# A change to a kernel

A Trainium2 kernel in Tile for eight cores. Each change is traced through the code before it is run; then its result is given, and at the end why.

## The inputs

From the reference program:

~~~python
kernel_name = 'mk_xattn_seq_d1_seqx_r4_0fcf36'
~~~

The reference program's inputs, by name, type and shape, before any split over the cores:

~~~text
x: bfloat16 [16, 256, 512]
ctx_2048: bfloat16 [16, 256, 512]
L0_xattn_Wq: bfloat16 [256, 256]
L0_xattn_Wk: bfloat16 [256, 256]
L0_xattn_Wv: bfloat16 [256, 256]
L0_xattn_Wo: bfloat16 [256, 256]
L0_xattn_ln_q_g: bfloat16 [256]
L0_xattn_ln_q_b: bfloat16 [256]
L0_xattn_ln_kv_g: bfloat16 [256]
L0_xattn_ln_kv_b: bfloat16 [256]
L0_xattn_ffn_ln_g: bfloat16 [256]
L0_xattn_ffn_ln_b: bfloat16 [256]
L0_xattn_W1: bfloat16 [256, 512]
L0_xattn_b1: bfloat16 [512]
L0_xattn_W2: bfloat16 [512, 256]
L0_xattn_b2: bfloat16 [256]
~~~

## The kernel

This version passes the check below.

~~~python
import math
import numpy as np
import ml_dtypes
import concourse.bass as bass
import concourse.tile as tile
from concourse import mybir
from concourse.libnrt import get_dma_mask_from_physical, logical_to_physical_core_id
BF = mybir.dt.bfloat16
F32 = mybir.dt.float32
I32 = mybir.dt.int32
ALU = mybir.AluOpType
ACT = mybir.ActivationFunctionType
AX = mybir.AxisListType
ET = mybir.EngineType
C, T, H, DH, NB = 256, 512, 16, 16, 2
EPS = 1e-5
SAFE_QK2 = 57600.0
def input_shard_spec():
    ax = ("core_a", "core_b", "hbm")
    return {"x": (ax, None, None), "ctx_2048": (ax, None, None)}
def _consts():
    pos = np.arange(T, dtype=np.float64)[:, None]
    div = np.exp(np.arange(0, C, 2, dtype=np.float64) * (-math.log(10000.0) / C))
    ang = pos * div
    pe = np.zeros((T, C))
    pe[:, 0::2] = np.sin(ang)
    pe[:, 1::2] = np.cos(ang)
    pe = pe.T.reshape(2, 128, T).transpose(1, 0, 2).reshape(128, 2 * T)
    ident = np.eye(128)
    mean = np.full((128, 128), 1.0 / C)
    ones = np.ones((128, 128))
    blk = np.zeros((128, 8))
    blk[np.arange(128), np.arange(128) // 16] = 1.0
    small = np.concatenate([ident, mean, ones, blk], axis=1)
    return pe.astype(ml_dtypes.bfloat16), small.astype(ml_dtypes.bfloat16), blk.astype(np.float32)
def kernel(tc: tile.TileContext, ins: dict, outs: list) -> None:
    nc = tc.nc
    W = {k.replace("L0_xattn_", ""): v for k, v in ins.items()}
    x_d, c_d, out_d = ins["x"], ins["ctx_2048"], outs[0]
    pe_np, small_np, mask_np = _consts()
    pe_d, small_d = nc.inline_tensor(pe_np, name="pe_tab"), nc.inline_tensor(small_np, name="small_tab")
    mask_d = nc.inline_tensor(mask_np, name="mask_tab")
    from contextlib import ExitStack
    with ExitStack() as es:
        pool = lambda name, bufs, **k: es.enter_context(tc.tile_pool(name=name, bufs=bufs, **k))
        cst = pool("cst", 1)
        wk = pool("wk", 2)
        pp = pool("pp", 10)
        psS = pool("psS", 3, space=bass.MemoryType.PSUM)
        psV = pool("psV", 1, space=bass.MemoryType.PSUM)
        psM = pool("psM", 1, space=bass.MemoryType.PSUM)
        pieces = [(0, 0, T), (1, 0, 256), (1, 256, 256)]
        land = [cst.tile([128, 8, 2 * n], BF, name=f"land{i}") for i, (_, _, n) in enumerate(pieces)]
        cc = es.enter_context(
            tc.collective(replica_groups=[list(range(8))], shared_outs=[l[:] for l in land], sems=3)
        )
        es.enter_context(tc.manual_schedule(engines={ET.Activation, ET.DVE, ET.PE, ET.Pool}))
        mm = nc.tensor.matmul
        V, G, A = nc.vector, nc.gpsimd, nc.scalar
        xr = [cst.tile([128, 2, T], BF, name=f"xr{b}") for b in range(NB)]
        cr = [cst.tile([128, 2, T], BF, name=f"cr{b}") for b in range(NB)]
        pe = cst.tile([128, 2, T], BF, name="pe")
        small = cst.tile([128, 392], BF, name="small")
        mask = cst.tile([128, 8], F32, name="mask")
        wqkv = cst.tile([128, 2, 3, C], BF, name="wqkv")
        vec = {}
        view = lambda d, b: d[b].rearrange("(k p) t -> p k t", p=128)
        ldw = lambda eng, i, n: eng.dma_start(out=wqkv[:, :, i, :], in_=W[n].rearrange("(k p) c -> p k c", p=128))
        def ldv(eng, n):
            k = 4 if n == "b1" else 2
            vec[n] = cst.tile([128, k], BF, name="v_" + n)
            eng.dma_start(out=vec[n][:], in_=W[n].rearrange("(k p) -> p k", p=128))
        nc.sync.dma_start(out=xr[0][:], in_=view(x_d, 0))
        A.dma_start(out=pe[:], in_=pe_d[:].rearrange("p (k t) -> p k t", k=2))
        nc.sync.dma_start(out=small[:], in_=small_d[:])
        A.dma_start(out=cr[0][:], in_=view(c_d, 0))
        ldw(nc.sync, 0, "Wq")
        ldv(A, "ln_q_g")
        ldw(nc.sync, 1, "Wk")
        for n in ("ln_kv_g", "ln_q_b"):
            ldv(G, n)
        G.dma_start(out=mask[:], in_=mask_d[:])
        ldw(nc.sync, 2, "Wv")
        nc.sync.dma_start(out=cr[1][:], in_=view(c_d, 1))
        nc.sync.dma_start(out=xr[1][:], in_=view(x_d, 1))
        wo = cst.tile([128, 2, C], BF, name="wo")
        w1 = cst.tile([128, 2, 2 * C], BF, name="w1")
        w2 = cst.tile([128, 4, C], BF, name="w2")
        A.preload_act_table_set("natural_log_exp_and_others")
        ident, meanm, ones, blk = (small[:, 0:128], small[:, 128:256], small[:, 256:384], small[:, 384:392])
        QM = [cst.tile([128, H, T], BF, name=f"QM{b}") for b in range(NB)]
        KA = [[cst.tile([128, T], BF, name=f"KA{b}{e}") for e in range(2)] for b in range(NB)]
        KB = [[cst.tile([128, T], BF, name=f"KB{b}{e}") for e in range(2)] for b in range(NB)]
        VA = [cst.tile([128, 4, H, 17], BF, name=f"VA{b}") for b in range(NB)]
        neghalf = cst.tile([128, 4], F32, name="neghalf")
        zero = cst.tile([128, T], BF, name="zero")
        V.memset(zero[:], 0.0)
        V.memset(neghalf[:], -0.5)
        V.memset(QM[0][:, 4:8, :], 0.0)
        for b in range(NB):
            G.memset(VA[b][:, :, :, 16:17], 1.0)
            for e in range(2):
                V.memset(KB[b][e][0:64, :], 1.0)
        zb = lambda n: zero[:].unsqueeze(1).to_broadcast([128, n, T])
        nc.sync.dma_start(out=QM[0][:, 8:16, :], in_=zb(8))
        nc.sync.dma_start(out=QM[1][:], in_=zb(16))
        nc.sync.dma_start(out=wo[:], in_=W["Wo"].rearrange("(k p) c -> p k c", p=128))
        nc.sync.dma_start(out=w1[:], in_=W["W1"].rearrange("(k p) c -> p k c", p=128))
        nc.sync.dma_start(out=w2[:], in_=W["W2"].rearrange("(k p) c -> p k c", p=128))
        for n in ("ln_kv_b", "ffn_ln_g", "ffn_ln_b", "b1", "b2"):
            ldv(G, n)
        def misc(shape, dt=F32, big=False):
            if big:
                return psS.tile(shape, dt, name="S")
            return psM.tile(shape, dt, name="M")
        wc = cst.tile([128, 2, 3, C], BF, name="wc")
        w1c = cst.tile([128, 2, 2 * C], BF, name="w1c")
        bq = cst.tile([128, 2], F32, name="bq")
        b1f = cst.tile([128, 4], F32, name="b1f")
        b2f = cst.tile([128, 2], F32, name="b2f")
        gf = cst.tile([128, 2], F32, name="gf")
        bqf = cst.tile([128, 2], F32, name="bqf")
        bvc = cst.tile([128, 2], BF, name="bvc")
        gkf = cst.tile([128, 2], F32, name="gkf")
        def matvec(ps, w, v, n):
            for m in range(n):
                for k in range(2):
                    mm(ps[:, m : m + 1], w[:, k, m * 128 : m * 128 + 128], v[:, k : k + 1], start=k == 0, stop=k == 1)
        def prep_w1():
            wg = wk.tile([128, 2, 2 * C], BF, name="wg1", bufs=1)
            for k in range(2):
                V.tensor_scalar(wg[:, k, :], w1[:, k], vec["ffn_ln_g"][:, k : k + 1], None, ALU.mult)
            yield
            ps = misc([128, T])
            for k in range(2):
                mm(ps[:], meanm, wg[:, k, :], start=k == 0, stop=k == 1)
            for k in range(2):
                V.tensor_tensor(w1c[:, k], wg[:, k, :], ps[:], ALU.subtract)
            yield
        def prep_bias():
            ps = misc([128, 8])
            matvec(ps[:, 0:2], wqkv[:, :, 2, :], vec["ln_kv_b"], 2)
            matvec(ps[:, 2:6], w1, vec["ffn_ln_b"], 4)
            V.tensor_copy(bvc[:], ps[:, 0:2])
            V.tensor_tensor(b1f[:], ps[:, 2:6], vec["b1"][:], ALU.add)
            V.tensor_copy(b2f[:], vec["b2"][:])
            yield
            ps = misc([128, 2])
            matvec(ps, wo, bvc, 2)
            V.tensor_tensor(bqf[:], ps[:], vec["ln_q_b"][:], ALU.add)
            yield
        def stat_mm(ps, xp, sq, n):
            for i, src in enumerate((xp, sq)):
                for t in range(n // 128):
                    for k in range(2):
                        mm(ps[:, i, t : t + 1], src[:, k, t * 128 : t * 128 + 128], meanm[:, 0:1], start=k == 0, stop=k == 1)
        def rstd(ps, n, act=False):
            nt = n // 128
            st = wk.tile([128, 2, 4], F32, name="st", bufs=4)
            V.tensor_copy(st[:, :, :nt], ps[:, :, :nt])
            nm2 = wk.tile([128, 4], F32, name="nm2")
            V.scalar_tensor_tensor(nm2[:, :nt], st[:, 0, :nt], -1.0, st[:, 0, :nt], ALU.mult, ALU.mult)
            ve = wk.tile([128, 4], F32, name="ve")
            V.scalar_tensor_tensor(ve[:, :nt], st[:, 1, :nt], EPS, nm2[:, :nt], ALU.add, ALU.add)
            rs = wk.tile([128, 4], F32, name="rs", bufs=4)
            if act:
                ln = wk.tile([128, 4], F32, name="ln")
                A.activation(ln[:, :nt], ve[:, :nt], ACT.Ln)
                A.activation(rs[:, :nt], ln[:, :nt], ACT.Exp, scale=-0.5)
            else:
                G.tensor_tensor(rs[:, :nt], ve[:, :nt], neghalf[:, :nt], ALU.pow)
            return st, rs
        def diag(col, n):
            dg = wk.tile([128, T], BF, name="dg")
            for t in range(n // 128):
                V.tensor_scalar(dg[:, t * 128 : t * 128 + 128], ident, col[:, t : t + 1], None, ALU.mult)
            return dg
        def proj(ps, i, e, src):
            for k in range(2):
                mm(ps, wc[:, k, i, e * 128 : e * 128 + 128], src[:, k, :], start=k == 0, stop=k == 1)
        rq = [cst.tile([128, 2, T], BF, name=f"rq{b}") for b in range(NB)]
        bcs = [cst.tile([128, 3, T], BF, name=f"bcs{b}") for b in range(NB)]
        qcs = [cst.tile([128, 2, T], BF, name=f"qc{b}") for b in range(NB)]
        cp = [cst.tile([128, 2, T], BF, name=f"cp{b}") for b in range(NB)]
        xp = [cst.tile([128, 2, T], BF, name=f"xp{b}") for b in range(NB)]
        prod = cst.tile([1, 2], F32, name="prod")
        flag = cst.tile([1, 1], I32, name="flag")
        st_x, rs_x, rs_c = {}, {}, {}
        def k_done(b, e):
            G.tensor_copy(KB[b][e][64:128, :], KA[b][e][64:128, :])
        def q_mask(b, e, qt, j, E=V):
            E.tensor_scalar(QM[b][:, 8 * e + j, :], qt, bq[:, e : e + 1], mask[:, j : j + 1], ALU.add, ALU.mult)
        def q_done(b, e, qt, js):
            V.tensor_scalar(qcs[b][:, e, :], qt, bq[:, e : e + 1], None, ALU.add)
            for j in js:
                nc.sync.dma_start(out=QM[b][16 * j : 16 * j + 16, 8 * e + j, :], in_=qcs[b][16 * j : 16 * j + 16, e, :])
        def job_k(b, e):
            ps = misc([128, T])
            proj(ps[:], 1, e, cp[b])
            V.tensor_tensor(KA[b][e][:], ps[:], bcs[b][:, 0, :], ALU.mult)
            k_done(b, e)
        def job_q(b, e):
            ps = misc([128, T])
            proj(ps[:], 0, e, xp[b])
            qt = wk.tile([128, T], BF, name="qt")
            V.tensor_tensor(qt[:], ps[:], bcs[b][:, 1, :], ALU.mult)
            q_done(b, e, qt[:], range(8))
        def job_v(b, tt):
            ps = misc([128, 2, C])
            for t in range(2):
                kt = tt * 2 + t
                for k in range(2):
                    mm(ps[:, t, :], cp[b][:, k, kt * 128 : kt * 128 + 128], wc[:, k, 2, :], start=k == 0, stop=k == 1)
            for t in range(2):
                kt = tt * 2 + t
                V.tensor_scalar(
                    VA[b][:, kt, :, 0:16], ps[:, t, :].rearrange("p (h d) -> p h d", h=H), rs_c[b][:, kt : kt + 1], None, ALU.mult
                )
        def job_bc(b, i, col):
            dg = diag(col, T)
            yield
            ps = misc([128, T])
            mm(ps[:], ones, dg[:], start=True, stop=True)
            V.tensor_copy(bcs[b][:, i, :], ps[:])
            yield
        def job_mr(b):
            mr = wk.tile([128, 4], F32, name="mr")
            V.tensor_tensor(mr[:], st_x[b][:, 0, :], rs_x[b][:], ALU.mult)
            yield from job_bc(b, 2, mr)
        def job_res(b):
            for k in range(2):
                G.tensor_tensor(rq[b][:, k, :], xp[b][:, k, :], bcs[b][:, 1, :], ALU.mult)
                G.tensor_tensor(rq[b][:, k, :], rq[b][:, k, :], bcs[b][:, 2, :], ALU.subtract)
            yield
            yield
            yield
            yield
            yield
            for k in range(2):
                V.tensor_scalar(rq[b][:, k, :], rq[b][:, k, :], gf[:, k : k + 1], bqf[:, k : k + 1], ALU.mult, ALU.add)
            yield
        sqq = {}
        def job_sq(b):
            sqq[b] = wk.tile([128, 2, 2, T], BF, name="sqq", bufs=1)
            E = V if b else G
            for e in range(2):
                E.tensor_tensor(sqq[b][:, 1, e], KA[b][e][:], KA[b][e][:], ALU.mult)
            E.tensor_tensor(sqq[b][:, 0], qcs[b][:], qcs[b][:], ALU.mult)
        def job_check(b):
            ps = misc([128, 2, 4, 2, 8])
            for i in range(2):
                for t in range(4):
                    for e in range(2):
                        mm(ps[:, i, t, e, :], sqq[b][:, i, e, t * 128 : t * 128 + 128], blk, start=True, stop=True)
            mx = wk.tile([128, 2], BF, name="mx")
            V.tensor_reduce(mx[:], ps[:].rearrange("p i t h e -> p i (t h e)"), AX.X, ALU.max)
            yield
            ps = misc([1, 2, 128])
            for i in range(2):
                mm(ps[:, i, :], mx[:, i : i + 1], ident, start=True, stop=True)
            m2 = wk.tile([1, 2], F32, name="m2")
            V.tensor_reduce(m2[:], ps[:], AX.X, ALU.max)
            V.tensor_tensor(prod[:, b : b + 1], m2[:, 0:1], m2[:, 1:2], ALU.mult)
            if b:
                mxp = wk.tile([1, 1], F32, name="mxp")
                V.tensor_reduce(mxp[:], prod[:], AX.X, ALU.max)
                V.tensor_scalar(flag[:], mxp[:], SAFE_QK2, None, ALU.is_gt)
            yield
        sq = [wk.tile([128, 2, T], BF, name="sq") for _ in range(2)]
        wg = wk.tile([128, 2, 3, C], BF, name="wg0", bufs=1)
        pa = psS.tile([128, 2, T], F32, name="S")
        pb = psS.tile([128, 2, T], F32, name="S")
        pc = psS.tile([128, 2, T], F32, name="S")
        qraw = wk.tile([128, T], BF, name="qraw", bufs=1)
        kraw = wk.tile([128, T], BF, name="kraw", bufs=1)
        def wgain(i, g, eng):
            for k in range(2):
                if eng == "act":
                    A.activation(wg[:, k, i, :], wqkv[:, k, i, :], ACT.Copy, scale=g[:, k : k + 1])
                else:
                    V.tensor_scalar(wg[:, k, i, :], wqkv[:, k, i, :], g[:, k : k + 1], None, ALU.mult)
        def wcentre(i, ps, part):
            for k in range(2):
                if part == 0:
                    mm(ps, meanm, wg[:, k, i, :], start=k == 0, stop=k == 1)
                else:
                    V.tensor_tensor(wc[:, k, i, :], wg[:, k, i, :], ps, ALU.subtract)
        pw = psV.tile([128, T], F32, name="pv")
        def warm(n):
            for _ in range(n):
                mm(pw[:], zero[:, 0:128], zero[:], start=True, stop=True)
        def diag2(col):
            dg = wk.tile([128, T], BF, name="dg")
            for t in range(4):
                o = dg[:, t * 128 : t * 128 + 128]
                if t < 2:
                    V.tensor_scalar(o, ident, col[:, t : t + 1], None, ALU.mult)
                else:
                    A.activation(o, ident, ACT.Copy, scale=col[:, t : t + 1])
            return dg
        warm(10)
        for k in range(2):
            V.tensor_tensor(xp[0][:, k], xr[0][:, k], pe[:, k], ALU.add)
        A.activation(sq[0][:, 0], xp[0][:, 0], ACT.Square)
        V.tensor_tensor(sq[0][:, 1], xp[0][:, 1], xp[0][:, 1], ALU.mult)
        for k in range(2):
            V.tensor_tensor(cp[0][:, k], cr[0][:, k], pe[:, k], ALU.add)
            A.activation(sq[1][:, k], cp[0][:, k], ACT.Square)
        V.tensor_copy(gkf[:], vec["ln_kv_g"][:])
        wgain(0, vec["ln_q_g"], "dve")
        pst = psM.tile([128, 2, 2, 4], F32, name="M")
        stat_mm(pst[:, 0], xp[0], sq[0], T)
        wcentre(0, pa[:, 0, 0:C], 0)
        warm(1)
        stat_mm(pst[:, 1], cp[0], sq[1], T)
        st_x[0], rs_x[0] = rstd(pst[:, 0], T, True)
        wgain(1, gkf, "act")
        wcentre(0, pa[:, 0, 0:C], 1)
        wcentre(1, pa[:, 1, 0:C], 0)
        dgx = diag2(rs_x[0])
        proj(pb[:, 0, :], 0, 0, xp[0])
        mm(pc[:, 0, :], ones, dgx[:], start=True, stop=True)
        warm(2)
        A.copy(qraw[:], pb[:, 0, :])
        _, rs_c[0] = rstd(pst[:, 1], T, True)
        wcentre(1, pa[:, 1, 0:C], 1)
        psb = psM.tile([128, 2], F32, name="M")
        matvec(psb, wqkv[:, :, 0, :], vec["ln_q_b"], 2)
        V.tensor_copy(bq[:], psb[:])
        proj(pb[:, 1, :], 1, 0, cp[0])
        qt0 = wk.tile([128, T], BF, name="qt")
        V.tensor_tensor(qt0[:], qraw[:], pc[:, 0, :], ALU.mult)
        dgc = diag2(rs_c[0])
        A.copy(kraw[:], pb[:, 1, :])
        warm(2)
        mm(pc[:, 1, :], ones, dgc[:], start=True, stop=True)
        warm(2)
        for j in range(2):
            q_mask(0, 0, qt0[:], j)
        for j in range(2, 4):
            q_mask(0, 0, qt0[:], j, G)
        for o in range(2):
            V.tensor_tensor(KA[0][0][:, o * 256 : o * 256 + 256], kraw[:, o * 256 : o * 256 + 256],
                            pc[:, 1, o * 256 : o * 256 + 256], ALU.mult)
        k_done(0, 0)
        wgain(2, gkf, "act")
        A.copy(bcs[0][:, 1, :], pc[:, 0, :])
        A.copy(bcs[0][:, 0, :], pc[:, 1, :])
        q_done(0, 0, qt0[:], range(4, 8))
        def ksel(b, h):
            return (KA if h % 8 < 4 else KB)[b][h // 8]
        def fill(b):
            for e in range(2):
                V.memset(KA[b][e][64:65, :], 1.0)
            for h in range(H):
                row = 64 if h % 8 < 4 else 0
                mt = wk.tile([128, 4, 128], BF, name="mt", bufs=1)
                V.memset(mt[:], 0.0)
                for t in range(4):
                    ps = psM.tile([128, T], F32, name="M")
                    mm(ps[:], QM[b][:, h, t * 128 : t * 128 + 128], ksel(b, h)[:], start=True, stop=True)
                    V.tensor_reduce(mt[:, t, row : row + 1], ps[:], AX.X, ALU.max, negate=True)
                ps = psM.tile([128, T], F32, name="M")
                for t in range(4):
                    mm(ps[:, t * 128 : t * 128 + 128], mt[:, t], ident, start=True, stop=True)
                V.tensor_tensor(QM[b][:, h, :], QM[b][:, h, :], ps[:], ALU.add)
        ctx = [cst.tile([128, n // 128, C], BF, name=f"ctx{i}") for i, (_, _, n) in enumerate(pieces)]
        class Unit:
            def __init__(self, piece, pair, kk):
                self.b, self.q0, self.nq = pieces[piece]
                self.piece, self.pair, self.kk = piece, pair, kk
                self.kpb = T // self.nq if self.nq in (128, 256) else 1
                self.ctx = ctx[piece]
            def tiles(self):
                for jj in range(2):
                    for m in range(self.kpb):
                        yield jj, 2 * self.pair + jj, self.kk * self.kpb + m, m * self.nq
            def qk(self, S=None):
                self.S = S if S is not None else psS.tile([128, 2, T], F32, name="S")
                for jj, h, kt, o in self.tiles():
                    mm(self.S[:, jj, o : o + self.nq], ksel(self.b, h)[:, kt * 128 : kt * 128 + 128],
                       QM[self.b][:, h, self.q0 : self.q0 + self.nq], start=True, stop=True)
            def ex(self):
                n = self.nq * self.kpb
                self.P = pp.tile([128, 2, T], BF, name="P")
                A.activation(self.P[:, :, :n], self.S[:, :, :n], ACT.Exp, scale=0.25)
            def pvm(self, state):
                ntq = self.nq // 128
                g = self.pair // 2
                first = self.pair % 2 == 0 and self.kk == 0
                if first:
                    state["pv"] = psV.tile([128, ntq, 4, 17], F32, name="pv")
                pv = state["pv"]
                for jj, h, kt, o in self.tiles():
                    for t in range(ntq):
                        mm(pv[:, t, h % 4, :], self.P[:, jj, o + t * 128 : o + t * 128 + 128], VA[self.b][:, kt, h, :],
                           start=first, stop=kt == 3, skip_group_check=True)
                        first = False
                if self.pair % 2 == 1 and self.kk == 4 // self.kpb - 1:
                    rc = wk.tile([128, 4, 4], F32, name="rc")
                    V.reciprocal(rc[:, :ntq], pv[:, :, :, 16])
                    V.tensor_tensor(
                        self.ctx[:, :, 64 * g : 64 * g + 64].rearrange("p t (j d) -> p t j d", j=4),
                        pv[:, :, :, 0:16],
                        rc[:, :ntq].unsqueeze(3).to_broadcast([128, ntq, 4, 16]),
                        ALU.mult,
                    )
        def units(piece):
            nq = pieces[piece][2]
            kpb = T // nq if nq in (128, 256) else 1
            return [Unit(piece, p, kk) for p in range(8) for kk in range(4 // kpb)]
        ob = [cst.tile([128, 2, n], BF, name=f"ob{i}") for i, (_, _, n) in enumerate(pieces)]
        hs = [cst.tile([128, 4, n], BF, name=f"hs{i}") for i, (_, _, n) in enumerate(pieces)]
        hp = [cst.tile([128, 4, n], F32, name=f"hp{i}") for i, (_, _, n) in enumerate(pieces[:2])]
        rr = [cst.tile([128, 2, n], BF, name=f"rr{i}") for i, (_, _, n) in enumerate(pieces)]
        cT = [cst.tile([128, 2, n], BF, name=f"cT{i}") for i, (_, _, n) in enumerate(pieces)]
        rz = [cst.tile([128, 2, n], BF, name=f"rz{i}") for i, (_, _, n) in enumerate(pieces)]
        rsr = {}
        def p_tr(i, ks=(0, 1), big=False):
            ntq = pieces[i][2] // 128
            tp = misc([128, 2, T], BF, big=big)
            for k in ks:
                for t in range(ntq):
                    nc.tensor.transpose(tp[:, k, t * 128 : t * 128 + 128], ctx[i][:, t, k * 128 : k * 128 + 128], ident)
            n = pieces[i][2]
            V.tensor_copy(cT[i][:, ks[0] : ks[-1] + 1, :], tp[:, ks[0] : ks[-1] + 1, :n])
        def p_wo(i, ms):
            b, q0, n = pieces[i]
            ps = misc([128, len(ms), n])
            for a, m in enumerate(ms):
                for k in range(2):
                    mm(ps[:, a, :], wo[:, k, m * 128 : m * 128 + 128], cT[i][:, k, :], start=k == 0, stop=k == 1)
            sl = slice(ms[0], ms[-1] + 1)
            V.tensor_tensor(rr[i][:, sl, :], ps[:], rq[b][:, sl, q0 : q0 + n], ALU.add)
        def p_sq(i):
            sq = wk.tile([128, 2, T], BF, name="sq")
            G.tensor_tensor(sq[:, :, : pieces[i][2]], rr[i][:], rr[i][:], ALU.mult)
            return sq
        def p_stat(i, sq):
            n = pieces[i][2]
            ps = misc([128, 2, 4])
            stat_mm(ps, rr[i], sq, n)
            rsr[i] = rstd(ps, n)[1]
        def p_bc(i):
            n = pieces[i][2]
            dg = diag(rsr[i], n)
            yield
            ps = misc([128, T])
            mm(ps[:, :n], ones, dg[:, :n], start=True, stop=True)
            bc = wk.tile([128, T], BF, name="bcr")
            V.tensor_copy(bc[:, :n], ps[:, :n])
            for k in range(2):
                V.tensor_tensor(rz[i][:, k, :], rr[i][:, k, :], bc[:, :n], ALU.mult)
            yield
        def w1_mm(ps, i, m):
            for k in range(2):
                mm(ps, w1c[:, k, m * 128 : m * 128 + 128], rz[i][:, k, :], start=k == 0, stop=k == 1)
        def p_w1(i, ms):
            n = pieces[i][2]
            ps = misc([128, len(ms), n])
            for a, m in enumerate(ms):
                w1_mm(ps[:, a, :], i, m)
            for a, m in enumerate(ms):
                V.tensor_scalar(hp[i][:, m, :], ps[:, a, :], b1f[:, m : m + 1], None, ALU.add)
        def gelu(i):
            A.activation(hs[i][:], hp[i][:], ACT.Gelu)
        def p_w2(i, ms, big=False):
            n = pieces[i][2]
            ps = misc([128, len(ms), n], big=big)
            for a, m in enumerate(ms):
                for k in range(4):
                    mm(ps[:, a, :], w2[:, k, m * 128 : m * 128 + 128], hs[i][:, k, :], start=k == 0, stop=k == 3)
            for a, m in enumerate(ms):
                V.scalar_tensor_tensor(ob[i][:, m, :], ps[:, a, :], b2f[:, m : m + 1], rr[i][:, m, :], ALU.add, ALU.add)
        def send(i):
            b, q0, n = pieces[i]
            dst = lambda k: out_d[:, k * 128 : k * 128 + 128, q0 : q0 + n].rearrange("(r b) p t -> b p r t", b=2)[b]
            for arm in tc.SwitchCoreId([ET.Pool, ET.SP], n=128):
                rank = arm.logical % 8
                to = logical_to_physical_core_id(arm.logical - rank, arm.node_id_4)
                me = int(arm) % 128
                if rank:
                    cc.remote_dma(
                        land[i][:, rank, :], ob[i][:].rearrange("p k t -> p (k t)"), remote_sem=cc.sems[i],
                        pid=to % 8, routing_id=arm.pa.rid, dma_engine_mask=get_dma_mask_from_physical(me, to),
                    )
                else:
                    cc.wait_entry_barrier(synchronizes=[land[i][:]])
                    tot = 0
                    for r in range(1, 8):
                        src = logical_to_physical_core_id(arm.logical + r, arm.node_id_4)
                        tot += bin(get_dma_mask_from_physical(src, to)).count("1")
                    cc.wait_inc(cc.sems[i], tot, acquire=[land[i][:]])
                    for k in range(2):
                        nc.sync.dma_start(out=dst(k)[:, 0], in_=ob[i][:, k, :])
                        nc.sync.dma_start(out=dst(k)[:, 1:8], in_=land[i][:, 1:8, k * n : k * n + n])
        U = units(0) + units(1) + units(2)
        n0, n1 = len(units(0)), len(units(0)) + len(units(1))
        at = {}
        def put(u, f):
            at.setdefault(u, []).append(f)
        def spread(us, make):
            box = []
            def go():
                if not box:
                    box.append(make())
                next(box[0])
            for u in us:
                put(u, go)
        def v0():
            psv = misc([128, C])
            wcentre(2, psv[:], 0)
            wcentre(2, psv[:], 1)
        sqs = {}
        def sq1(src, key):
            sqs[key] = wk.tile([128, 2, T], BF, name="sq")
            G.tensor_tensor(sqs[key][:], src[:], src[:], ALU.mult)
        def stat1(src, key):
            ps = misc([128, 2, 4])
            stat_mm(ps, src, sqs[key], T)
            return rstd(ps, T)
        def stat1c():
            rs_c[1] = stat1(cp[1], "c")[1]
        def stat1x():
            st_x[1], rs_x[1] = stat1(xp[1], "x")
        def add1(dst, src):
            V.tensor_tensor(dst[:], src[:], pe[:], ALU.add)
        put(0, v0)
        put(0, lambda: add1(cp[1], cr[1]))
        put(0, lambda: sq1(cp[1], "c"))
        put(1, lambda: job_v(0, 0))
        put(1, lambda: add1(xp[1], xr[1]))
        put(1, lambda: sq1(xp[1], "x"))
        put(2, lambda: job_v(0, 1))
        put(3, lambda: job_k(0, 1))
        put(4, lambda: job_q(0, 1))
        put(6, stat1c)
        put(8, stat1x)
        put(8, lambda: job_sq(0))
        spread((9, 11), lambda: job_bc(1, 0, rs_c[1]))
        spread((11, 12), lambda: job_bc(1, 1, rs_x[1]))
        put(13, lambda: job_k(1, 0))
        put(14, lambda: job_q(1, 0))
        put(15, lambda: job_k(1, 1))
        put(16, lambda: job_q(1, 1))
        put(17, lambda: job_sq(1))
        spread((17, 19), lambda: job_check(0))
        put(18, lambda: job_v(1, 0))
        spread((21, 23), lambda: job_check(1))
        put(22, lambda: job_v(1, 1))
        put(23, lambda: V.tensor_copy(gf[:], vec["ln_q_g"][:]))
        spread((23, 25), lambda: job_mr(0))
        spread((26, 28), prep_bias)
        spread((24, 27), prep_w1)
        spread((29, 31, 32, 33, 34, 35), lambda: job_res(0))
        spread((32, 34), lambda: job_mr(1))
        spread((35, 36, 37, 38, 39, 42), lambda: job_res(1))
        a = n0
        put(a + 2, lambda: p_tr(0))
        put(a + 4, lambda: p_wo(0, (0,)))
        put(a + 5, lambda: p_wo(0, (1,)))
        put(a + 5, lambda: sqs.__setitem__("r0", p_sq(0)))
        put(a + 9, lambda: p_stat(0, sqs["r0"]))
        spread((a + 11, a + 12), lambda: p_bc(0))
        for m in range(4):
            put(a + 14 + m, lambda m=m: p_w1(0, (m,)))
        a = n1
        put(a + 2, lambda: p_tr(1))
        put(a + 3, lambda: p_wo(1, (0, 1)))
        put(a + 3, lambda: sqs.__setitem__("r1", p_sq(1)))
        put(a + 5, lambda: p_stat(1, sqs["r1"]))
        spread((a + 7, a + 8), lambda: p_bc(1))
        put(a + 9, lambda: p_w1(1, (0, 1)))
        put(a + 10, lambda: p_w1(1, (2, 3)))
        def gelus():
            gelu(0)
            gelu(1)
            A.preload_act_table_set("natural_log_exp_and_others")
        put(a + 11, gelus)
        put(a + 12, lambda: p_w2(0, (0,)))
        put(a + 13, lambda: p_w2(0, (1,)))
        put(a + 13, lambda: send(0))
        U[0].qk()
        U[1].qk()
        state = {}
        done = 0
        for i, u in enumerate(U):
            u.ex()
            if i + 2 < len(U):
                U[i + 2].qk()
            lag = 4 if i < 8 else 1
            if i + 1 == n0:
                lag = 0
            while done <= i - lag:
                U[done].pvm(state)
                done += 1
            for f in at.get(i, ()):
                f()
            if i + 1 == n0:
                val = nc.values_load(flag[0:1, 0:1], engines=[ET.PE, ET.DVE, ET.Activation], min_val=0, max_val=1,
                                     skip_runtime_bounds_check_because="a comparison writes 0 or 1")
                with tc.If(val != 0):
                    fill(0)
                    st2 = {}
                    for w in units(0):
                        w.qk()
                        w.ex()
                        w.pvm(st2)
                    fill(1)
                    for w in U[n0 : n0 + 2]:
                        w.qk(w.S)
        p_tr(2, (0,))
        while done < len(U):
            U[done].pvm(state)
            done += 1
        p_tr(2, (1,))
        b, q0, n = pieces[2]
        ps = psS.tile([128, 2, n], F32, name="S")
        for m in range(2):
            for k in range(2):
                mm(ps[:, m, :], wo[:, k, m * 128 : m * 128 + 128], cT[2][:, k, :], start=k == 0, stop=k == 1)
        V.tensor_tensor(rr[2][:], ps[:], rq[b][:, :, q0 : q0 + n], ALU.add)
        sq2 = wk.tile([128, 2, T], BF, name="sq")
        V.tensor_tensor(sq2[:, :, :n], rr[2][:], rr[2][:], ALU.mult)
        ps = misc([128, 2, 4])
        stat_mm(ps, rr[2], sq2, n)
        _, rs = rstd(ps, n, True)
        dg = diag(rs, n)
        p_w2(1, (0, 1), True)
        send(1)
        pbc = misc([128, T])
        mm(pbc[:, :n], ones, dg[:, :n], start=True, stop=True)
        V.tensor_tensor(rz[2][:], rr[2][:], pbc[:, :n].unsqueeze(1).to_broadcast([128, 2, n]), ALU.mult)
        dum = wk.tile([128, 4], F32, name="dum")
        A.activation(dum[:], neghalf[:], ACT.Gelu)
        ph = [psS.tile([128, 2, T], F32, name="S") for _ in range(2)]
        po = psS.tile([128, 2, T], F32, name="S")
        hm = [ph[0][:, 0, :n], ph[0][:, 1, :n], ph[1][:, 0, :n], ph[1][:, 1, :n]]
        for m in range(4):
            w1_mm(hm[m], 2, m)
            A.activation(hs[2][:, m, :], hm[m], ACT.Gelu, bias=b1f[:, m : m + 1])
        for k in range(4):
            for m in range(2):
                mm(po[:, m, :n], w2[:, k, m * 128 : m * 128 + 128], hs[2][:, k, :], start=k == 0, stop=k == 3)
        for m in range(2):
            V.scalar_tensor_tensor(ob[2][:, m, :], po[:, m, :n], b2f[:, m : m + 1], rr[2][:, m, :], ALU.add, ALU.add)
        send(2)
~~~

## The check

Each version is built for the chip and then run in the instruction-level simulator with its race detector on. The run must end, and the outputs must be finite and agree with the reference within bounds. A version can fail by a data race, a semaphore race, a deadlock, NaN or inf, wrong values, a read of memory that it has not written, or a refusal by the build. The simulator fills memory that was never written with NaN and refuses most reads of bytes that still belong to an earlier tile. Tile gives a tile its slot at its first write; tiles of one tag take their slots in the order in which the code first writes them, while other ready work may be reordered; a deadlock over slots is found when the kernel is built.

## Change 1, to the kernel above

~~~diff
--- before.py
+++ after.py
@@ -271,8 +271,8 @@
         pa = psS.tile([128, 2, T], F32, name="S")
         pb = psS.tile([128, 2, T], F32, name="S")
         pc = psS.tile([128, 2, T], F32, name="S")
-        qraw = wk.tile([128, T], BF, name="qraw", bufs=1)
-        kraw = wk.tile([128, T], BF, name="kraw", bufs=1)
+        qraw = wk.tile([128, 2, T], BF, name="qraw", bufs=1)
+        kraw = wk.tile([128, 2, T], BF, name="kraw", bufs=1)
         def wgain(i, g, eng):
             for k in range(2):
                 if eng == "act":
@@ -311,7 +311,6 @@
         pst = psM.tile([128, 2, 2, 4], F32, name="M")
         stat_mm(pst[:, 0], xp[0], sq[0], T)
         wcentre(0, pa[:, 0, 0:C], 0)
-        warm(1)
         stat_mm(pst[:, 1], cp[0], sq[1], T)
         st_x[0], rs_x[0] = rstd(pst[:, 0], T, True)
         wgain(1, gkf, "act")
@@ -320,19 +319,21 @@
         dgx = diag2(rs_x[0])
         proj(pb[:, 0, :], 0, 0, xp[0])
         mm(pc[:, 0, :], ones, dgx[:], start=True, stop=True)
-        warm(2)
-        A.copy(qraw[:], pb[:, 0, :])
+        pq1 = psV.tile([128, T], F32, name="pv")
+        proj(pq1[:], 0, 1, xp[0])
+        A.copy(qraw[:, 0, :], pb[:, 0, :])
         _, rs_c[0] = rstd(pst[:, 1], T, True)
         wcentre(1, pa[:, 1, 0:C], 1)
         psb = psM.tile([128, 2], F32, name="M")
         matvec(psb, wqkv[:, :, 0, :], vec["ln_q_b"], 2)
         V.tensor_copy(bq[:], psb[:])
         proj(pb[:, 1, :], 1, 0, cp[0])
+        pk1 = psM.tile([128, T], F32, name="M")
+        proj(pk1[:], 1, 1, cp[0])
         qt0 = wk.tile([128, T], BF, name="qt")
-        V.tensor_tensor(qt0[:], qraw[:], pc[:, 0, :], ALU.mult)
+        V.tensor_tensor(qt0[:], qraw[:, 0, :], pc[:, 0, :], ALU.mult)
         dgc = diag2(rs_c[0])
-        A.copy(kraw[:], pb[:, 1, :])
-        warm(2)
+        A.copy(kraw[:, 0, :], pb[:, 1, :])
         mm(pc[:, 1, :], ones, dgc[:], start=True, stop=True)
         warm(2)
         for j in range(2):
@@ -340,13 +341,16 @@
         for j in range(2, 4):
             q_mask(0, 0, qt0[:], j, G)
         for o in range(2):
-            V.tensor_tensor(KA[0][0][:, o * 256 : o * 256 + 256], kraw[:, o * 256 : o * 256 + 256],
+            V.tensor_tensor(KA[0][0][:, o * 256 : o * 256 + 256], kraw[:, 0, o * 256 : o * 256 + 256],
                             pc[:, 1, o * 256 : o * 256 + 256], ALU.mult)
+        wgain(2, gkf, "act")
+        A.copy(qraw[:, 1, :], pq1[:])
+        A.copy(kraw[:, 1, :], pk1[:])
         k_done(0, 0)
-        wgain(2, gkf, "act")
         A.copy(bcs[0][:, 1, :], pc[:, 0, :])
         A.copy(bcs[0][:, 0, :], pc[:, 1, :])
         q_done(0, 0, qt0[:], range(4, 8))
+        G.tensor_tensor(cp[1][:], cr[1][:], pe[:], ALU.add)
         def ksel(b, h):
             return (KA if h % 8 < 4 else KB)[b][h // 8]
         def fill(b):
@@ -411,7 +415,7 @@
             return [Unit(piece, p, kk) for p in range(8) for kk in range(4 // kpb)]
         ob = [cst.tile([128, 2, n], BF, name=f"ob{i}") for i, (_, _, n) in enumerate(pieces)]
         hs = [cst.tile([128, 4, n], BF, name=f"hs{i}") for i, (_, _, n) in enumerate(pieces)]
-        hp = [cst.tile([128, 4, n], F32, name=f"hp{i}") for i, (_, _, n) in enumerate(pieces[:2])]
+        hp = [cst.tile([128, 4, n], F32, name=f"hp{i}") for i, (_, _, n) in enumerate(pieces[:1])]
         rr = [cst.tile([128, 2, n], BF, name=f"rr{i}") for i, (_, _, n) in enumerate(pieces)]
         cT = [cst.tile([128, 2, n], BF, name=f"cT{i}") for i, (_, _, n) in enumerate(pieces)]
         rz = [cst.tile([128, 2, n], BF, name=f"rz{i}") for i, (_, _, n) in enumerate(pieces)]
@@ -434,7 +438,7 @@
             V.tensor_tensor(rr[i][:, sl, :], ps[:], rq[b][:, sl, q0 : q0 + n], ALU.add)
         def p_sq(i):
             sq = wk.tile([128, 2, T], BF, name="sq")
-            G.tensor_tensor(sq[:, :, : pieces[i][2]], rr[i][:], rr[i][:], ALU.mult)
+            V.tensor_tensor(sq[:, :, : pieces[i][2]], rr[i][:], rr[i][:], ALU.mult)
             return sq
         def p_stat(i, sq):
             n = pieces[i][2]
@@ -523,63 +527,63 @@
             rs_c[1] = stat1(cp[1], "c")[1]
         def stat1x():
             st_x[1], rs_x[1] = stat1(xp[1], "x")
-        def add1(dst, src):
-            V.tensor_tensor(dst[:], src[:], pe[:], ALU.add)
+        def x1():
+            V.tensor_tensor(xp[1][:], xr[1][:], pe[:], ALU.add)
+            sqs["x"] = wk.tile([128, 2, T], BF, name="sq")
+            V.tensor_tensor(sqs["x"][:], xp[1][:], xp[1][:], ALU.mult)
+        def k01():
+            V.tensor_tensor(KA[0][1][:], kraw[:, 1, :], bcs[0][:, 0, :], ALU.mult)
+            k_done(0, 1)
+            qt = wk.tile([128, T], BF, name="qt")
+            V.tensor_tensor(qt[:], qraw[:, 1, :], bcs[0][:, 1, :], ALU.mult)
+            q_done(0, 1, qt[:], range(8))
         put(0, v0)
-        put(0, lambda: add1(cp[1], cr[1]))
-        put(0, lambda: sq1(cp[1], "c"))
         put(1, lambda: job_v(0, 0))
-        put(1, lambda: add1(xp[1], xr[1]))
-        put(1, lambda: sq1(xp[1], "x"))
-        put(2, lambda: job_v(0, 1))
-        put(3, lambda: job_k(0, 1))
-        put(4, lambda: job_q(0, 1))
-        put(6, stat1c)
-        put(8, stat1x)
+        put(1, lambda: sq1(cp[1], "c"))
+        put(2, x1)
+        put(3, lambda: job_v(0, 1))
+        put(3, k01)
+        put(5, stat1c)
+        put(6, stat1x)
+        spread((7, 8), lambda: job_bc(1, 0, rs_c[1]))
         put(8, lambda: job_sq(0))
-        spread((9, 11), lambda: job_bc(1, 0, rs_c[1]))
-        spread((11, 12), lambda: job_bc(1, 1, rs_x[1]))
-        put(13, lambda: job_k(1, 0))
+        spread((9, 10), lambda: job_bc(1, 1, rs_x[1]))
+        put(12, lambda: job_k(1, 0))
         put(14, lambda: job_q(1, 0))
-        put(15, lambda: job_k(1, 1))
-        put(16, lambda: job_q(1, 1))
-        put(17, lambda: job_sq(1))
-        spread((17, 19), lambda: job_check(0))
-        put(18, lambda: job_v(1, 0))
-        spread((21, 23), lambda: job_check(1))
-        put(22, lambda: job_v(1, 1))
+        put(16, lambda: job_k(1, 1))
+        put(18, lambda: job_q(1, 1))
+        put(19, lambda: job_sq(1))
+        spread((19, 20), lambda: job_check(0))
+        spread((22, 23), lambda: job_check(1))
+        put(25, lambda: job_v(1, 0))
+        put(27, lambda: job_v(1, 1))
         put(23, lambda: V.tensor_copy(gf[:], vec["ln_q_g"][:]))
-        spread((23, 25), lambda: job_mr(0))
-        spread((26, 28), prep_bias)
-        spread((24, 27), prep_w1)
-        spread((29, 31, 32, 33, 34, 35), lambda: job_res(0))
-        spread((32, 34), lambda: job_mr(1))
-        spread((35, 36, 37, 38, 39, 42), lambda: job_res(1))
+        spread((27, 29), lambda: job_mr(0))
+        spread((30, 31), prep_bias)
+        spread((29, 33), prep_w1)
+        spread((30, 31, 32, 33, 34, 35), lambda: job_res(0))
+        spread((32, 35), lambda: job_mr(1))
+        spread((36, 37, 38, 39, 40, 43), lambda: job_res(1))
         a = n0
-        put(a + 2, lambda: p_tr(0))
-        put(a + 4, lambda: p_wo(0, (0,)))
-        put(a + 5, lambda: p_wo(0, (1,)))
-        put(a + 5, lambda: sqs.__setitem__("r0", p_sq(0)))
-        put(a + 9, lambda: p_stat(0, sqs["r0"]))
-        spread((a + 11, a + 12), lambda: p_bc(0))
+        put(a + 5, lambda: p_tr(0))
+        put(a + 7, lambda: p_wo(0, (0,)))
+        put(a + 9, lambda: p_wo(0, (1,)))
+        put(a + 10, lambda: sqs.__setitem__("r0", p_sq(0)))
+        put(a + 11, lambda: p_stat(0, sqs["r0"]))
+        spread((a + 13, a + 14), lambda: p_bc(0))
         for m in range(4):
-            put(a + 14 + m, lambda m=m: p_w1(0, (m,)))
+            put(a + 16 + 2 * m - (m == 3), lambda m=m: p_w1(0, (m,)))
         a = n1
-        put(a + 2, lambda: p_tr(1))
-        put(a + 3, lambda: p_wo(1, (0, 1)))
-        put(a + 3, lambda: sqs.__setitem__("r1", p_sq(1)))
-        put(a + 5, lambda: p_stat(1, sqs["r1"]))
-        spread((a + 7, a + 8), lambda: p_bc(1))
-        put(a + 9, lambda: p_w1(1, (0, 1)))
-        put(a + 10, lambda: p_w1(1, (2, 3)))
-        def gelus():
-            gelu(0)
-            gelu(1)
-            A.preload_act_table_set("natural_log_exp_and_others")
-        put(a + 11, gelus)
-        put(a + 12, lambda: p_w2(0, (0,)))
-        put(a + 13, lambda: p_w2(0, (1,)))
-        put(a + 13, lambda: send(0))
+        put(a + 6, lambda: gelu(0))
+        put(a + 6, lambda: A.preload_act_table_set("natural_log_exp_and_others"))
+        put(a + 7, lambda: p_w2(0, (0,)))
+        put(a + 7, lambda: p_w2(0, (1,)))
+        put(a + 8, lambda: send(0))
+        put(a + 8, lambda: p_tr(1))
+        put(a + 9, lambda: p_wo(1, (0, 1)))
+        put(a + 10, lambda: sqs.__setitem__("r1", p_sq(1)))
+        put(a + 11, lambda: p_stat(1, sqs["r1"]))
+        spread((a + 13, a + 14), lambda: p_bc(1))
         U[0].qk()
         U[1].qk()
         state = {}
@@ -609,39 +613,45 @@
                     fill(1)
                     for w in U[n0 : n0 + 2]:
                         w.qk(w.S)
+        A.preload_act_table_set("gelu_and_others")
+        b, q0, n = pieces[2]
         p_tr(2, (0,))
         while done < len(U):
             U[done].pvm(state)
             done += 1
+        def ffn1(i):
+            ph = [psS.tile([128, 2, T], F32, name="S") for _ in range(2)]
+            for m in range(4):
+                o = ph[m // 2][:, m % 2, :n]
+                w1_mm(o, i, m)
+                A.activation(hs[i][:, m, :], o, ACT.Gelu, bias=b1f[:, m : m + 1])
+        def ffn2(i):
+            po = psS.tile([128, 2, T], F32, name="S")
+            for k in range(4):
+                for m in range(2):
+                    mm(po[:, m, :n], w2[:, k, m * 128 : m * 128 + 128], hs[i][:, k, :], start=k == 0, stop=k == 3)
+            return po
+        def ffn3(i, po):
+            for m in range(2):
+                V.scalar_tensor_tensor(ob[i][:, m, :], po[:, m, :n], b2f[:, m : m + 1], rr[i][:, m, :], ALU.add, ALU.add)
+        ffn1(1)
         p_tr(2, (1,))
-        b, q0, n = pieces[2]
-        ps = psS.tile([128, 2, n], F32, name="S")
+        ps = misc([128, 2, n])
         for m in range(2):
             for k in range(2):
                 mm(ps[:, m, :], wo[:, k, m * 128 : m * 128 + 128], cT[2][:, k, :], start=k == 0, stop=k == 1)
         V.tensor_tensor(rr[2][:], ps[:], rq[b][:, :, q0 : q0 + n], ALU.add)
-        sq2 = wk.tile([128, 2, T], BF, name="sq")
-        V.tensor_tensor(sq2[:, :, :n], rr[2][:], rr[2][:], ALU.mult)
+        sq2 = p_sq(2)
+        po = ffn2(1)
         ps = misc([128, 2, 4])
         stat_mm(ps, rr[2], sq2, n)
-        _, rs = rstd(ps, n, True)
+        _, rs = rstd(ps, n)
+        ffn3(1, po)
         dg = diag(rs, n)
-        p_w2(1, (0, 1), True)
         send(1)
         pbc = misc([128, T])
         mm(pbc[:, :n], ones, dg[:, :n], start=True, stop=True)
         V.tensor_tensor(rz[2][:], rr[2][:], pbc[:, :n].unsqueeze(1).to_broadcast([128, 2, n]), ALU.mult)
-        dum = wk.tile([128, 4], F32, name="dum")
-        A.activation(dum[:], neghalf[:], ACT.Gelu)
-        ph = [psS.tile([128, 2, T], F32, name="S") for _ in range(2)]
-        po = psS.tile([128, 2, T], F32, name="S")
-        hm = [ph[0][:, 0, :n], ph[0][:, 1, :n], ph[1][:, 0, :n], ph[1][:, 1, :n]]
-        for m in range(4):
-            w1_mm(hm[m], 2, m)
-            A.activation(hs[2][:, m, :], hm[m], ACT.Gelu, bias=b1f[:, m : m + 1])
-        for k in range(4):
-            for m in range(2):
-                mm(po[:, m, :n], w2[:, k, m * 128 : m * 128 + 128], hs[2][:, k, :], start=k == 0, stop=k == 3)
-        for m in range(2):
-            V.scalar_tensor_tensor(ob[2][:, m, :], po[:, m, :n], b2f[:, m : m + 1], rr[2][:, m, :], ALU.add, ALU.add)
+        ffn1(2)
+        ffn3(2, ffn2(2))
         send(2)
~~~

### Trace

1. The hunks in order.
   - `qraw`, `kraw` grow to `[128, 2, T]` (pool `wk`, bufs 1).
   - `warm(1)` goes.
   - One `warm(2)` after the `pc[:, 0, :]` matmul gives way to `pq1 = psV.tile(..., name="pv")` and `proj(pq1[:], 0, 1, xp[0])`.
   - `pk1` joins psM tag M, with `proj(pk1[:], 1, 1, cp[0])`. The `warm(2)` after the `kraw` copy goes.
   - `wgain(2, ...)` moves ahead of `k_done`. Copies of `pq1`, `pk1` into plane 1 of `qraw`, `kraw` are added, and GpSimd writes `cp[1]`.
   - `hp` shrinks to one entry.
   - `p_sq` moves to VectorE.
   - The job schedule is rewritten (`x1`, `k01`, new `put` indices).
   - The tail becomes `ffn1`, `ffn2`, `ffn3` for pieces 1 and 2, with a preload of `gelu_and_others`.

2. Sizes. `qraw` and `kraw` each gain 512 × 2 = 1024 bytes per partition. The dropped `hp[1]` gives back 4 × 256 × 4 = 4096 bytes. SBUF use falls.

3. PSUM. `psS` is 3 slots of `[128, 2, 512]` F32, which is 4 KiB or two banks each, so six banks. `psV` and `psM` have one slot of one bank each. All eight banks are taken, and the Trainium skill's PSUM page gives eight per partition. Hence `pv` has exactly one slot, and `pw`, `pq1` and `state["pv"]`, all made with `name="pv"`, must take turns in it. A separate slot for `pq1` would need a ninth bank.

4. Who holds that slot when `pq1` is first written? `pw = psV.tile([128, T], F32, name="pv")` is first written by `warm(10)`, so `pw` takes the slot there. It is handed on when `pw` is released, and a release depends on every accessor of the tile. The accessors of `pw` are the calls of `warm`, whose body is `mm(pw[:], zero[:, 0:128], zero[:], start=True, stop=True)`.

5. Which `warm` calls remain? The old code had `warm(10)`, `warm(1)`, `warm(2)` after the `pc[:, 0, :]` matmul, `warm(2)` after the `kraw` copy, and `warm(2)` after the `pc[:, 1, :]` matmul. The diff removes the second, third and fourth. The fifth stands as a context line: `mm(pc[:, 1, :], ones, dgc[:], start=True, stop=True)` followed by `warm(2)`. The closure still names `pw`, which is never rebound.

6. TensorE order around it. The sequence in the changed code is:
   - `warm(10)`, the first write of `pw`;
   - the statistics, `wcentre(0)`, `wcentre(1)`, `proj(pb[:, 0, :])` and the `pc[:, 0, :]` matmul;
   - `proj(pq1[:], 0, 1, xp[0])`, the first write of `pq1`;
   - `matvec(psb, ...)`, `proj(pb[:, 1, :])`, `proj(pk1[:])`, the `pc[:, 1, :]` matmul;
   - `warm(2)`, the last two writes of `pw`.

   The first matmul of `proj(pq1...)` needs the only `pv` slot, so it needs the release of `pw`, so it needs the final `warm(2)`. Both are TensorE matmuls.

7. Could the scheduler put the two warm matmuls first? `tc.manual_schedule(engines={ET.Activation, ET.DVE, ET.PE, ET.Pool})` lists PE, so TensorE keeps the written order. The Trainium skill's TensorE page adds that only LDWEIGHTS is pulled ahead while MATMULs stay in program order. Moreover the warm matmuls stand behind the `pc[:, 1, :]` matmul, itself behind `proj(pq1)`. The cycle is: `proj(pq1)` waits for the release of `pw`; that waits for `warm(2)`; that stands behind `proj(pq1)` on the same engine.

8. Could it instead be an overwrite, with `warm(2)` destroying `pq1` before `A.copy(qraw[:, 1, :], pq1[:])`? That needs `pq1` to receive the bytes while `pw` still has accessors to come, and the release rule forbids it. The slot cannot be granted, so the fault appears at slot allocation, before any simulation. In the passing code, the next `pv` tile is `state["pv"]`, first written in `U[0].pvm` after every `warm`, so this cycle is new.

9. psM. `psb` is consumed by `V.tensor_copy(bq[:], psb[:])` before `pk1` is first written. `pk1` is read by `A.copy(kraw[:, 1, :], pk1[:])`, before `v0` asks for the next M tile at unit 0. `pst`'s last read, inside `rstd(pst[:, 1], ...)`, precedes `psb`. These hand over in order.

10. New operands. `G.tensor_tensor(cp[1][:], cr[1][:], pe[:], ALU.add)` is SBUF only. `p_sq` on VectorE has both inputs in SBUF, from partition 0. `k01` reads `kraw` plane 1, `qraw` plane 1 and `bcs[0]`, all written by the ScalarE copies before the loop. `cp[1]` is written before `sq1(cp[1], "c")` at unit 1.

11. Schedule, with n0 = 32 and n1 = 48 of 64 units. `rs_c[1]` comes at 5 and is used at 7; `rs_x[1]` comes at 6 and is used at 9. `k01` at 3 precedes `job_sq(0)` at 8. At 19 `job_sq(1)` asks VectorE for the one `sqq` slot before `job_check(0)` is coded, but the matmuls that release it are on TensorE and need nothing from that VectorE write, so no cycle forms there. `job_mr(0)` ends at 29 before `job_res(0)` starts at 30, and `prep_bias` ends at 31 before `bqf` is read at 35. `p_w1(0)` falls at 48, 50, 52, 53, before `gelu(0)` at 54. `p_bc(1)` ends at 62, before `ffn1(1)`.

12. Tail. `ffn1(1)` takes two S tiles and `ffn2(1)` the third. `ffn1(2)` reuses the first two after their Gelu reads, and `ffn2(2)` the third after `ffn3(1, po)`. `hp[1]` is no longer named, since no `p_w1(1, ...)` or `gelu(1)` remains.

13. Weighing. The only fault found is the `pv` slot: `proj(pq1[:], 0, 1, xp[0])` waits on a `warm(2)` written later on the same in-order engine. It does not depend on timing and is met when slots are assigned. The forecast is a deadlock found at the build.

Verdict before the run: it deadlocks (chance of passing: 3 in 100).

### Result

The version deadlocked.

~~~text
concourse.bass_interp.DeadlockException: Deadlock detected!
Tile pv_296 (needed by I-297, InstMatmult from kernel.py::180) is waiting for a slot of tag 'pv' (without tag= or offset=, a tile's tag is its name) of pool 'psV' (bufs=1); all of that tag's slots are held by pv_215.
If the tiles on a line above must be live at the same time, raise bufs= for their tag or give some of them another tag.
Core 0, ins I-298, InstMatmult from kernel.py::180 deadlocked waiting for instruction I-297, InstMatmult from kernel.py::180 to start in instruction I-298
Core 0, ins I-313, InstMatmult from kernel.py::128 deadlocked waiting for instruction I-298, InstMatmult from kernel.py::180 to start in instruction I-313
Core 0, ins I-314, InstMatmult from kernel.py::128 deadlocked waiting for instruction I-313, InstMatmult from kernel.py::128 to start in instruction I-314
Core 0, ins I-315, InstMatmult from kernel.py::128 deadlocked waiting for instruction I-314, InstMatmult from kernel.py::128 to start in instruction I-315
Core 0, ins I-317, InstTensorCopy from kernel.py::329 deadlocked waiting for instruction I-314, InstMatmult from kernel.py::128 to complete in instruction I-317
Core 0, ins I-317, InstTensorCopy from kernel.py::329 deadlocked waiting for instruction I-316, InstMatmult from kernel.py::128 to complete in instruction I-317
Core 0, ins I-318, InstMatmult from kernel.py::180 deadlocked waiting for instruction I-316, InstMatmult from kernel.py::128 to start in instruction I-318
Core 0, ins I-319, InstMatmult from kernel.py::180 deadlocked waiting for instruction I-318, InstMatmult from concourse/kernel
~~~

## Trying a fix

Steps 4 to 7 found it: `pv_215` is `pw`, `pv_296` is `pq1`, and I-297 is its first `proj` matmul, ahead of the surviving `warm(2)`. The repair ends `pw`'s accesses before `pq1`; deleting that filler keeps the new projection.

~~~diff
--- before.py
+++ after.py
@@ -336,5 +336,4 @@
         A.copy(kraw[:, 0, :], pb[:, 1, :])
         mm(pc[:, 1, :], ones, dgc[:], start=True, stop=True)
-        warm(2)
         for j in range(2):
             q_mask(0, 0, qt0[:], j)
~~~

With only `warm(10)` left, `pw` is released before `proj(pq1[:], 0, 1, xp[0])`, and `pq1` after its ScalarE copy, ahead of `state["pv"]`. No bank or buffer is added, and no result reads `pw`. The remaining risk is a second fault hidden in the rewritten schedule, the `gelu_and_others` preload or the tail; the single `sqq` and M slots hand over when traced, so a pass is likely. Chance of passing: 86 in 100.

The patched version passed the check.

The pass confirms that, with that `warm(2)` gone, the slot passes from `pw` to `pq1` and that no second fault stops the check; the patched version was not run on a chip. The patch cures the fault and keeps the new projections. It gives up two filler matmuls whose result nothing reads. Moving them ahead of `proj(pq1[:], 0, 1, xp[0])` is another place to mend, which no run tested.

## Why change 1 failed

The deciding rule comes from the code and the message: tiles of one name in a pool with bufs=1, without `tag=`, `offset=` or a `bufs=` of their own, share one slot, and a tile keeps it until its last accessor is done. That accessor must not stand behind the next tile's first write on an engine held to written order. In the original kernel the next `"pv"` tile, `state["pv"]`, was first written after every `warm`.

On a chip. The build stops while the instructions are being ordered, so no program exists and nothing reaches a chip.

The trace in hindsight. The forecast of a deadlock at the build was right. Steps 4 to 7 decided it, and they hold: the slot taken at `warm(10)`, the surviving `warm(2)` found as a context line, and PE held to written order by `manual_schedule`.

Recounted and agreeing: 2048 bytes of growth against 4096 freed, eight banks, n0 = 32, n1 = 48, 64 units, `p_w1(0)` at 48, 50, 52, 53.

The pass of the patched version bears out, for the check, what steps 9 to 12 concluded on psM, `sqq`, `hp` and the tail. The trace named no second fault, and none showed.

To carry over. When a change adds a tile to a tag with a single slot, find the last use of the tile that already holds it, including calls through a closure such as `warm`. If that use is written after the new tile's first write on the same in-order engine, or waits for an instruction that is, the slot can never be granted.
